# A change to a kernel

A Trainium2 kernel in raw Bass. Each change is traced through the code before it is run; then its result is given, and at the end why.

## The inputs

From the reference program:

~~~python
kernel_name = 'mk_gnn_preln_d4_gnn_r8_39b5a3'
~~~

The reference program's inputs, by name, type and shape:

~~~text
x: float32 [6250, 128]
src: int32 [106250]
dst: int32 [106250]
edge_attr_128: float32 [106250, 128]
edge_attr_128_n2: float32 [106250, 128]
edge_weight: float32 [106250]
L0_gnn_Wl1: float32 [128, 128]
L0_gnn_bl1: float32 [128]
L0_gnn_Wr1: float32 [128, 128]
L0_gnn_br1: float32 [128]
L0_gnn_att1: float32 [8, 16]
L0_gnn_bias1: float32 [128]
L0_gnn_Wl2: float32 [128, 64]
L0_gnn_bl2: float32 [64]
L0_gnn_Wr2: float32 [128, 64]
L0_gnn_br2: float32 [64]
L0_gnn_att2: float32 [1, 64]
L0_gnn_bias2: float32 [64]
L0_gnn_Wlin: float32 [64, 128]
L0_gnn_blin: float32 [128]
L1_gnn_W: float32 [128, 128]
L1_gnn_b: float32 [128]
L1_gnn_ln_gamma: float32 [128]
L1_gnn_ln_beta: float32 [128]
L2_gnn_W1: float32 [128, 128]
L2_gnn_b1: float32 [128]
L2_gnn_W2: float32 [128, 128]
L2_gnn_b2: float32 [128]
L2_gnn_g1: float32 [128]
L2_gnn_be1: float32 [128]
L2_gnn_W3: float32 [128, 128]
L2_gnn_b3: float32 [128]
L2_gnn_g2: float32 [128]
L2_gnn_be2: float32 [128]
L3_gnn_W_init: float32 [128, 128]
L3_gnn_W1: float32 [128, 128]
L3_gnn_b1: float32 [128]
L3_gnn_W2: float32 [128, 128]
L3_gnn_b2: float32 [128]
L3_gnn_W3: float32 [128, 128]
L3_gnn_b3: float32 [128]
~~~

## The kernel

This version passes the check below. Parts that the changes do not touch are left out, as marked.

~~~python
from contextlib import ExitStack
import numpy as np
import concourse.bass as bass
from concourse import mybir
ALU = mybir.AluOpType
ACT = mybir.ActivationFunctionType
F32 = mybir.dt.float32
I32 = mybir.dt.int32
BF16 = mybir.dt.bfloat16
AX_X = mybir.AxisListType.X
DVE = mybir.EngineType.DVE
PE = mybir.EngineType.PE
SP = mybir.EngineType.SP
POOL = mybir.EngineType.Pool
ACTE = mybir.EngineType.Activation
P = 128
N, D, E = 6250, 128, 106250
# ... lines 18 to 23 left out
GT = 4
RING = 4
DEEP = 12
# ... lines 27 to 31 left out
TILES = -(-((E + NB * (P - 1)) // P) // (GT * RING)) * GT * RING
GROUPS = TILES // GT
TCOL = -(-TILES // P)
TTAB = TCOL * P
# ... lines 36 to 38 left out
SLOPE = 0.2
NCH = 7
WMAX = D + 2 * H1 + 2
# ... lines 42 to 72 left out
        assert [s.num for s in self.pool] == list(self.ids)
# ... lines 74 to 91 left out
def wait(eng, sem, value):
    if not (isinstance(value, int) and value <= 0):
        eng.wait_ge(sem, value)
def pipeline(nc, pieces):
    most = max(late for _, late in pieces)
    def step(turn, u):
        for piece, late in pieces:
            slot = (u - late) % RING
            own = turn + (u - late - slot) // RING
            q = own * RING + slot
            if isinstance(q, int) and not 0 <= q < GROUPS:
                continue
            piece(q, slot, own)
    for t in range(GROUPS + most):
        step(t // RING, t % RING)
def gnn(nc, A, out):
    S = Sems(nc)
    ve, ac, pe, po, sp = nc.vector, nc.scalar, nc.tensor, nc.gpsimd, nc.sync
    with ExitStack() as ctx:
# ... lines 111 to 114 left out
        ident = sb("ident", [P, P])
        iota_row = sb("iota_row", [P, P])
        iota_col = sb("iota_col", [P, 1])
        ones = sb("ones", [P, P])
        real = sb("real", [P, P])
        before = sb("before", [P, P])
        beyond = sb("beyond", [P, GT, P])
        X = sb("X", [P, NB, D])
        ROOMS = sb("BUF", [P, 3 * NB, D])
        BUF = [ROOMS[:, i * NB:(i + 1) * NB, :] for i in range(3)]
        ACC = sb("ACC", [P, NB * WMAX])
        TABS = sb("TABS", [P, 8 * TTAB])
        LOCAL, WEIGHT, NEWSEG, KEY, TOTAL, LATER = (TABS[:, i * TTAB:(i + 1) * TTAB] for i in (0, 1, 3, 4, 5, 6))
# ... lines 128 to 136 left out
        attT = sb("attT", [P, H1])
# ... lines 138 to 143 left out
        G = sb("G", [P, RING, GT, D + H1])
        OH = sb("OH", [P, 2, GT, P])
# ... lines 146 to 148 left out
        bias = sb("bias", [P, D])
        gain = sb("gain", [P, D])
        att = sb("att", [P, D])
# ... lines 152 to 175 left out
        def psum(stack, name, shape):
            named[0] += 1
            return stack.enter_context(nc.psum_tensor(f"{name}_{named[0]}", shape, F32))
# ... lines 179 to 197 left out
        def wide(a, n=NB):
            return a.unsqueeze(1).broadcast_to([P, n, a.shape[1]])
# ... lines 200 to 377 left out
        def turned_round(number, starts):
# ... lines 379 to 397 left out
            for eng, kind, name, mine in ((sp, SP, "sync", range(0, CYCLE, 2)), (ac, ACTE, "scalar", range(1, CYCLE, 2))):
                at = first_block(eng, kind)
                settle(eng, name)
                for b in mine:
                    eng.dma_start(X[:, b, :], A["x"][bass.ds(at * P + b * P, P), :]).then_inc(S("x_loaded"), 16)
# ... lines 403 to 407 left out
        def tile_tables():
# ... lines 409 to 424 left out
            scaled = st[0][:, 40:40 + TCOL]
# ... lines 426 to 671 left out
        def dense(src, weight, dst, K=D, M=D, bias_of=None, scale=None, prepare=None, store=None,
# ... lines 673 to 681 left out
            with ExitStack() as ps:
# ... lines 683 to 719 left out
                def move(c, half):
# ... lines 721 to 730 left out
                    if store is not None:
                        sp.wait_ge(moved, c + 1)
                        settle(sp, "sync")
                        sp.dma_start(store.rearrange("(b p) d -> p b d", p=P)[:, at, :], to).then_inc(S("stored"), 16)
# ... lines 735 to 756 left out
                if store is not None:
                    sp.wait_ge(S("stored"), 16 * count)
            S.end_stage()
            begin()
        def two_dense(name, H, C, K, XL, XR, tab, rstd=None, blend=None):
            W = H * C
# ... lines 763 to 767 left out
            gap, inside = span[:, 0:H], span[:, H1:H1 + H]
# ... lines 769 to 773 left out
            with ExitStack() as ps:
# ... lines 775 to 779 left out
                def loads():
# ... lines 781 to 784 left out
                    sp.dma_start(att[:, 0:W], spread(A[f"L0_gnn_att{name}"].rearrange("h c -> (h c)"), W)
                                 ).then_inc(S("att"), 16)
                    sp.dma_start(attc[0:W, :], A[f"L0_gnn_att{name}"].rearrange("h (c a) -> (h c) a", a=1)
                                 ).then_inc(S("att"), 16)
                def store(c):
                    sp.wait_ge(S("moved"), 2 * c + 2)
                    settle(sp, "sync")
                    sp.dma_start(tab.rearrange("(b p) d -> p b d", p=P)[:, chunk(c)[1], :], XL[:, chunk(c)[1], :]
                                 ).then_inc(S("stored"), 16)
# ... lines 794 to 799 left out
                def mix(c):
# ... lines 801 to 811 left out
                    ve.tensor_tensor(m, m, wide(bias[:, 0:K], chunk(c)[0]), ALU.add).then_inc(S("mixed"), 1)
                def bend(c):
# ... lines 814 to 817 left out
                    ac.activation(POS[c % 2][:, 0:cols], MIX[c % 2][:, 0:cols], ACT.Relu).then_inc(S("bent"), 1)
# ... lines 819 to 830 left out
                def copy(c):
# ... lines 832 to 834 left out
                    ac.activation(XT[0:K, c % 2, 0:cols], tp[c % 2][0:K, 0:cols], ACT.Copy,
                                  bias=-1.0 if blend else 0.0).then_inc(S("copied"), 1)
# ... lines 837 to 859 left out
                def attention():
# ... lines 861 to 865 left out
                    ve.wait_ge(S("att"), 32)
# ... lines 867 to 902 left out
                sp.wait_ge(S("stored"), 16 * CHUNKS)
            S.end_stage()
        def meanwhile(row, width, steps):
            if row is not None:
                sp.dma_start(bias[:, 0:width], spread(row, width)).then_inc(S("row"), 16)
# ... lines 908 to 911 left out
        def blocks_of(engine, q):
            return nc.values_load_multi_w_load_instructions(
                BLOCK[0:1, bass.ds(q * GT, GT)], engines=(engine,), min_val=0, max_val=NB - 1,
                skip_runtime_bounds_check_because="a tile's block is a count of blocks, less one")[1]
# ... lines 916 to 926 left out
        def gathered(eng, q):
            eng.wait_ge(S(f"gathered{q % DEEP}"), 16 * GT * (q // DEEP + 1))
        def one_hot(tile, k, j, weighted=False):
# ... lines 930 to 992 left out
        def mixed_pass(xw, scale, result, ring_at, beside):
            meanwhile(*beside)
            RA = [at[:, r * CB * CB:(r + 1) * CB * CB, :].rearrange("p b d -> p (b d)") for at in ring_at for r in range(3)]
            R = G[:, :, :, :].rearrange("p r t d -> p (r t d)")[:, 0:RING * GT * D].rearrange(
# ... lines 997 to 1116 left out
        def three_passes(less_mean, rstd):
# ... lines 1118 to 1125 left out
            R = room[:, 0:deep_ring * GT * P].rearrange("p (r t d) -> p r t d", r=deep_ring, t=GT)
# ... lines 1127 to 1158 left out
            with ExitStack() as ps:
# ... lines 1160 to 1283 left out
                def hots(m):
# ... lines 1285 to 1287 left out
                    for j in range(GT):
                        last = one_hot(HOTS[m % 2], m % NEAR * GT, j, weighted=True)
                    last.then_inc(S("hot"), 1)
                def add_near(p, q):
                    m = p * NEAR + q
                    ve.wait_ge(S("near_summed"), m + 1)
                    blocks = blocks_of(DVE, q)
                    for j in range(GT):
                        at = rows[p][:, bass.ds(blocks[j], 1), :].rearrange("p a d -> p (a d)")
# ... lines 1297 to 1305 left out
                def finish(p, k):
# ... lines 1307 to 1312 left out
                    ve.tensor_tensor(t, rows[p][:, at, :].rearrange("p b d -> p (b d)"), DROW[m % 2][:, 0:blocks * P],
                                     ALU.mult).then_inc(S("scaled"), 1)
                    ve.wait_ge(S("scaled"), m + 1)
# ... lines 1316 to 1344 left out
                def copy_turned(c):
# ... lines 1346 to 1348 left out
                    ac.activation(XT[:, c % 2, 0:cols], turned[c % 2][:, 0:cols], ACT.Relu).then_inc(S("copied"), 1)
                def copy_hidden(c):
                    cols = chunk(c)[0] * P
                    ac.wait_ge(S("hidden"), c + 1)
                    ac.activation(HT[:, chunk(c)[2]], hidden[c % 2][:, 0:cols], ACT.Copy).then_inc(S("hidden_copied"), 1)
# ... lines 1354 to 1360 left out
                def store_rows(p, k):
# ... lines 1362 to 1366 left out
                def store_result(k):
# ... lines 1368 to 1370 left out
                    given = nc.values_load_multi_w_load_instructions(
                        GIVEN[0:1, b:b + len(whole)], engines=(ACTE,), min_val=0, max_val=CYCLE - 1,
                        skip_runtime_bounds_check_because="a block's place in the input")[1] if len(whole) else []
                    settle(ac, "scalar")
                    for i, to in zip(whole, given):
                        ac.dma_start(out[bass.ds(to * P, P), :], rows[2][:, i, :]).then_inc(S("stored"), 16)
                    if b + w == NB:
                        ac.dma_start(out[CYCLE * P:N, :], rows[2][0:LAST, CYCLE, :]).then_inc(S("stored"), 16)
                def shift_up(p, k):
# ... lines 1380 to 1383 left out
                    ac.activation(XT[:, m % 2, 0:cols], T[m % 2][:, 0:cols], ACT.Relu if p < 2 else ACT.Identity,
                                  bias=shifts[p]).then_inc(S("ready"), 1)
                def copy_loop(p, i):
# ... lines 1387 to 1389 left out
                    ac.activation(rows[p][:, at, :].rearrange("p b d -> p (b d)"), hidden[m % 2][:, 0:w * P], ACT.Copy
                                  ).then_inc(S("looped"), 1)
                def on_scalar():
                    load_dinv(0)
                    load_dinv(1)
                    for c in range(KS):
# ... lines 1396 to 1398 left out
                        if c >= 3:
                            store_rows(-1, c - 3)
                    copy_hidden(KS - 1)
                    for c in range(KS - 3, KS):
                        store_rows(-1, c)
                    for p in range(3):
                        for i in range(FREE_PARTS):
                            copy_loop(p, i)
                        for k in range(KS + 2):
# ... lines 1408 to 1410 left out
                            if k > 1 and p < 2:
                                store_rows(p, k - 2)
                            elif k > 1:
                                store_result(k - 2)
                    ac.wait_ge(S("stored"), 16 * NB)
# ... lines 1416 to 1422 left out
        def pair_pass(acc):
            PD, RD, HD, FREE = 10, 8, 6, 4
# ... lines 1425 to 1429 left out
            R = TABS[:, 3 * TTAB:3 * TTAB + RD * GT * D].rearrange("p (r t d) -> p r t d", r=RD, t=GT)
            four = G[:, :, :, :].rearrange("p r t d -> p (r t d)")[:, 0:4 * GT * P].rearrange(
                "p (r t e) -> p r t e", r=4, t=GT)
            HOTS = [four[:, i] for i in range(4)] + [OH[:, i] for i in range(2)]
            assert len(HOTS) == HD
# ... lines 1435 to 1439 left out
            with ExitStack() as ps:
                pre = [psum(ps, f"pre{i}", [P, GT, P]) for i in range(FREE)]
                sums = [psum(ps, f"sums{i}", [P, GT, P]) for i in range(FREE)]
                def gather_spots():
                    for g in range(SPOT_GROUPS):
                        wait(po, S("summed"), g - RD + 1)
                        settle(po, "pool")
                        for j in range(GT):
                            k = g * GT + j
                            po.indirect_dma_start(R[:, g % RD, j, :], None, table,
                                                  bass.IndirectOffsetOnAxis(ap=SPOT_SRC[:, k:k + 1], axis=0)
                                                  ).then_inc(S(f"gathered{g % RD}"), 16)
                def fetch_all(pairs):
                    cells = pairs.rearrange("(c p) d -> c p d", p=P)
                    for g in range(SPOT_GROUPS):
                        at = nc.values_load_multi_w_load_instructions(
                            START[0:1, bass.ds(g * GT, GT)], engines=(SP,), min_val=0, max_val=CELLS - 1,
# ... lines 1457 to 1459 left out
                        for j in range(GT):
                            sp.dma_start(PAIR[:, g % PD, j, :], cells[bass.ds(at[j], 1), :, :].rearrange("a p d -> p (a d)")
                                         ).then_inc(S(f"pair{g % PD}"), 16)
                def times_w(g, slot, turn):
# ... lines 1464 to 1466 left out
                    wait(pe, S("summed"), g - FREE + 1)
                    for j in range(GT):
                        m = pe.matmul(pre[g % FREE][:, j, :], PAIR[:, g % PD, j, 0:D], wmat[:, :], start=True, stop=True)
                    m.then_inc(S("pre_done"), 1)
                def sum_up(g, slot, turn):
# ... lines 1472 to 1476 left out
                    ve.tensor_tensor(rooms_of(g), pre[g % FREE][:, :, :], R[:, g % RD], ALU.add).then_inc(S("summed"), 1)
# ... lines 1478 to 1489 left out
                def hot(q, j):
                    if not 0 <= q < GROUPS:
                        return
                    if not j:
                        wait(ve, S("v_free"), q - HD + 1)
                    m = one_hot(HOTS[q % HD], q * GT, j)
                    if j == GT - 1:
                        m.then_inc(S("hot"), 1)
                def products(q, slot, turn):
                    rooms = nc.values_load_multi_w_load_instructions(
                        ROOM[0:1, bass.ds(q * GT, GT)], engines=(PE,), min_val=0, max_val=V_ROOMS - 1,
# ... lines 1501 to 1503 left out
                    wait(pe, S("added"), (q - FREE + 1) * GT)
                    for j in range(GT):
                        m = pe.matmul(sums[q % FREE][:, j, :], HOTS[q % HD][:, j, :],
                                      V[:, bass.ds(rooms[j], 1), :].rearrange("p a d -> p (a d)"), start=True, stop=True)
                    m.then_inc(S("v_free"), 1)
                def add_and_hots(u, slot, turn):
                    q = u - ADD_LATE
                    if q >= 0:
                        ve.wait_ge(S("v_free"), q + 1)
                        blocks = blocks_of(DVE, q)
                    for j in range(GT):
                        hot(u - BASE_LATE, j)
                        if q >= 0:
                            wait(ve, S("added"), q * GT + j)
                            at = acc[:, bass.ds(blocks[j], 1), :].rearrange("p a d -> p (a d)")
                            ve.tensor_tensor(at, at, sums[q % FREE][:, j, :], ALU.add).then_inc(S("added"), 1)
# ... lines 1520 to 1527 left out
                with sp.If(unsorted == 1):
                    fetch_all(pair_s)
                with sp.Else():
                    fetch_all(A["edge_pair"])
                gather_spots()
                for u in range(GROUPS + ADD_LATE):
                    for piece, late in ((times_w, 1), (sum_up, SUM_LATE), (gelu, SUM_LATE), (times_base, BASE_LATE),
                                        (products, PRODUCT_LATE)):
                        if piece is sum_up:
                            add_and_hots(u, 0, 0)
                        if 0 <= u - late < GROUPS:
                            piece(u - late, 0, 0)
                ve.wait_ge(S("added"), GROUPS * GT)
                sp.wait_ge(S("for_norms"), 16 * 8)
# ... lines 1542 to 1573 stand in the diff
                    wait(sp, S("oht"), q - 5)
                    settle(sp, "sync")
# ... lines 1576 to 1629 stand in the diff
                    n, g = q // 2, own[q // 2]
                    wait(sp, S("twins"), 2 * GT * (n - 1))
                    settle(sp, "sync")
                    rows = key_w[g * GT:(g + 1) * GT].rearrange("(a t) w e -> a t w e", a=1)
                    sp.dma_start(KEYS[:, n % 2], rows[:, :, 0].broadcast_to([P, GT, P])).then_inc(S(f"keys{n % 2}"), 16)
                    sp.dma_start(WROW[:, n % 2], rows[:, :, 1]).then_inc(S(f"keys{n % 2}"), 16)
                def spread_weights(q, slot, turn):
                    if q % 2 or q // 2 >= len(own):
# ... lines 1638 to 1645 stand in the diff
                    if q == 2 * len(own):
                        put_aside()
                    if q // 2 >= len(own):
                        return
                    n, g = q // 2, own[q // 2]
                    ve.wait_ge(S(f"keys{n % 2}"), 32 * (n // 2 + 1))
                    ve.wait_ge(S("wspread"), n + 1)
                    for j in range(GT // 2 * (q % 2), GT // 2 * (q % 2 + 1)):
# ... lines 1654 to 1660 stand in the diff
                                                later_mask[:, 0:GT - j, :], ALU.is_equal, ALU.mult,
                                                accum_out=LATER[:, k:k + 1]).then_inc(S("twins"), 1)
                def put_aside():
                    cols = slice(own[0] * GT, (own[-1] + 1) * GT)
                    ve.wait_ge(S("twins"), 2 * GT * len(own))
                    ve.scalar_tensor_tensor(LATER[:, cols], LOCAL[:, cols], float(P), LATER[:, cols],
                                            ALU.is_ge, ALU.add).then_inc(S("aside"), 1)
                    ve.wait_ge(S("aside"), 1)
                    ve.scalar_tensor_tensor(LATER[:, cols], LOCAL[:, cols], 0.0, LATER[:, cols],
                                            ALU.is_lt, ALU.add).then_inc(S("aside"), 1)
                    ve.wait_ge(S("aside"), 2)
                    done = 2
                    middle = (own[0] + own[-1] + 1) // 2
                    for s, e, i in ((own[0], middle, 0), (middle, own[-1] + 1, 1)):
                        ve.copy_predicated(PLACE[:, s * GT:e * GT].rearrange("p (g t) -> p g t", t=GT),
                                           LATER[:, s * GT:e * GT].bitcast(I32).rearrange("p (g t) -> p g t", t=GT),
                                           ASIDE[:, i * GT:(i + 1) * GT].unsqueeze(1).broadcast_to([P, e - s, GT])
                                           ).then_inc(S("aside"), 1)
                        done += 1
                    ve.wait_ge(S("aside"), done)
                def fill_one(q, slot, turn):
                    if q % 3 == 0 and units_left:
                        fill(1)
                    b = q - ONES_FROM
                    if half or not 0 <= b < HEAVY:
                        return
                    assert not units_left
                    if b == 0:
# ... lines 1689 to 1695 stand in the diff
                def store_rows(q, slot, turn):
# ... lines 1697 to 1721 stand in the diff
            L = TILES * H
            run = ACC[:, 0:L]
            opens, closes = (BUF[i][:, :, :].rearrange("p b d -> p (b d)").bitcast(BF16)[:, 0:L] for i in (2, 1))
            pieces = 5 if H > 1 else 2
            size, room = L // pieces, 3 * 512
            assert L % 2 == 0 and L % pieces == 0 and size <= room
            ends = st[0]
            row = st[1]
            begin()
            in_dram = head_d[0:P * L].rearrange("(c n) -> c n", c=P)
            W = H * C
            beside = BUF[2][:, :, :].rearrange("p b d -> p (b d)")[:, L // 2:]
            parts = -(-NB * W // beside.shape[1])
            def own_logits():
                most = -(-NB // parts)
                for low in range(0, NB, most):
# ... lines 1738 to 1740 left out
                    go(ve, lambda: ve.tensor_tensor(z, XL[:, at, :], XR[:, at, :], ALU.add))
                    go(ve, lambda: ve.scalar_tensor_tensor(z, z, SLOPE, z, ALU.mult, ALU.max))
                    go(ve, lambda: ve.tensor_tensor(z, z, wide(att[:, 0:W], n), ALU.mult))
                    go(ve, lambda: ve.tensor_reduce(self_l[:, at, :], z.rearrange("p b (h c) -> p b h c", h=H), AX_X, ALU.add))
# ... lines 1745 to 1762 left out
            def put_pens(pens):
                for n, (flip, full, k) in enumerate(turns):
# ... lines 1765 to 1771 left out
                    ac.activation(pens[:, n % 2, 0:size], given, ACT.Copy, **more).then_inc(S("pens"), 1)
            def carried(flip, lines):
                last = run[:, 0:1] if flip else run[:, L - 1:L]
                go(ve, lambda: ve.tensor_reduce(ends[:, 1:2], sums_of_pens[flip], AX_X, ALU.add))
# ... lines 1776 to 1778 left out
                for n in range(2):
                    go(pe, lambda: pe.matmul(lines[0:1, n * P:(n + 1) * P], ends[:, n:n + 1], ident[:, :],
# ... lines 1781 to 1793 left out
                go(pe, lambda: pe.matmul(lines[:, 2 * P:2 * P + 1], carry, ones[0:1, 0:1], start=True, stop=True))
# ... lines 1795 to 1822 left out
            with ExitStack() as ps:
                pens = psum(ps, "pens", [P, 2, room])
                lines = psum(ps, "lines", [P, 3 * P])
# ... lines 1826 to 1829 left out
        def gat_sums(acc, H, C, weights):
            W = H * C
            WA = W + 2 * H + weights
            WIDE = max(WA, D + 2 * H1)
            TH = GT * H
            RHS = BUF[2][:, :, :].rearrange("p b d -> p (b d)")[:, 0:RING * GT * WIDE].rearrange(
                "p (r t w) -> p r t w", r=RING, t=GT)
            at = -(-RING * GT * WIDE // P)
            HOT = BUF[2][:, at:at + RING * GT, :].rearrange("p (r t) d -> p r t d", r=RING)
            at += RING * GT
            MX = BUF[2][0:TH, at:at + RING, :]
            DIF = BUF[2][:, at + RING:at + 2 * RING, 0:TH].rearrange("p r (t h) -> p r t h", h=H)
            by_group = head_d[0:H * TILES * P].rearrange("(h g t e) -> g t h e", h=H, t=GT, e=P)
            whole, R, LOGIT = ring(W, H)
            with ExitStack() as ps:
                mcol = [psum(ps, f"mcol{i}", [P, 4 * P]) for i in range(2)]
                sums = [psum(ps, f"asum{i}", [P, GT, 2 * P]) for i in range(2)]
                adder = Adder(acc, sums, WA, "summed")
                def fetch_max(q, slot, turn):
                    wait(sp, S("mcol"), q - RING + 1)
                    settle(sp, "sync")
                    if H == 1:
                        sp.dma_start(MX[:, slot, :], by_group[q, :, 0, :]).then_inc(S(f"max{slot}"), 16)
                    else:
                        for t in range(GT):
                            sp.dma_start(MX[t * H:(t + 1) * H, slot, :], by_group[q, t]).then_inc(S(f"max{slot}"), 16)
                def fetch_rows(q, slot, turn):
                    wait(sp, S("rows"), 2 * (q - RING + 1))
                    settle(sp, "sync")
                    sp.dma_start(whole[:, slot, :], kept_d[bass.ds(q, 1), :, 0:GT * (W + H)]
                                 .rearrange("a p w -> p (a w)")).then_inc(S(f"got{slot}"), 16)
                def turn_max(q, slot, turn):
                    pe.wait_ge(S(f"max{slot}"), 16 * (1 if H == 1 else GT) * (turn + 1))
                    wait(pe, S("mfirst"), q - 1)
                    m = pe.matmul(mcol[slot % 2][:, 0:TH], MX[:, slot, :], ident[0:TH, 0:TH], start=True, stop=True)
# ... lines 1865 to 1867 left out
                def hots(q, slot, turn):
                    wait(ac, S("summed"), q - RING + 1)
                    for j in range(GT):
                        ac.activation(HOT[:, slot, j, :], iota_row[:, :], ACT.Abs, scale=-1.0,
                                      bias=LOCAL[:, bass.ds(q * GT + j, 1)]).then_inc(S("gap"), 1)
                def exps(q, slot, turn):
                    ac.wait_ge(S("dif"), q + 1)
                    ac.activation(RHS[:, slot, :, W:W + H], DIF[:, slot], ACT.Exp).then_inc(S("exp"), 1)
                    ac.wait_ge(S("gap"), (q + 1) * GT)
                    ac.activation(HOT[:, slot], HOT[:, slot], ACT.Relu, scale=-1.0, bias=1.0
                                  ).then_inc(S("hot"), 1)
                def weight_column(q, slot, turn):
                    if weights:
                        ve.tensor_copy(RHS[:, slot, :, W + 2 * H], WEIGHT[:, bass.ds(q * GT, GT)]
                                       ).then_inc(S("weighted"), 1)
                def less_max(q, slot, turn):
                    ve.wait_ge(S("mcol"), q + 1)
                    ve.wait_ge(S(f"got{slot}"), 16 * (turn + 1))
                    ve.tensor_tensor(DIF[:, slot], by_head(LOGIT[:, slot, :]), by_head(mcol[slot % 2][:, 0:TH]),
                                     ALU.subtract).then_inc(S("dif"), 1)
                def first_max(q, slot, turn):
                    ve.tensor_tensor(RHS[:, slot, :, W + H:W + 2 * H], by_head(mcol[slot % 2][:, 0:TH]),
                                     NEWSEG[:, bass.ds(q * GT, GT)].unsqueeze(2).broadcast_to([P, GT, H]), ALU.mult
                                     ).then_inc(S("mfirst"), 1)
                def rows(q, slot, part):
                    ve.wait_ge(S("exp"), q + 1)
                    half = slice(part * GT // 2, (part + 1) * GT // 2)
                    ve.tensor_tensor(RHS[:, slot, half, 0:W].rearrange("p t (h c) -> p t h c", h=H),
                                     R[:, slot, half, 0:W].rearrange("p t (h c) -> p t h c", h=H),
# ... lines 1897 to 1902 left out
                def products(q, slot, turn):
# ... lines 1904 to 1906 left out
                    if weights:
                        pe.wait_ge(S("weighted"), q + 1)
# ... lines 1909 to 1931 left out
                ve.memset(ACC[:, 0:NB * WA], 0.0).then_inc(S("cleared"), 1)
                if WIDE > WA:
                    ve.memset(RHS[:, :, :, WA:WIDE], 0.0).then_inc(S("padded"), 1)
                pipeline(nc, [(fetch_max, 0), (fetch_rows, 1), (turn_max, 2), (ve_step(less_max), 2),
# ... lines 1936 to 1938 left out
                ve.wait_ge(S("added"), GROUPS * GT)
            S.end_stage()
        def gat_layer(name, H, C, K, tab, XL, XR, rstd=None, blend=None):
            W = H * C
            half = int(name) - 1
            WA = W + 2 * H + half
            acc = ACC[:, 0:NB * WA].rearrange("p (b w) -> p b w", b=NB)
            self_l, m_e, m_all, c_e, c_s = (st[i][:, 0:NB * H].rearrange("p (b h) -> p b h", h=H)
                                            for i in (3, 0, 1, 2, 4))
            two_dense(name, H, C, K, XL, XR, tab, rstd, blend)
            gat_logits(tab, XR, H, C, half)
            merge(MERGES[half][1])
            edge_max(H, C, XL, XR, self_l)
# ... lines 1952 to 1954 left out
            sp.dma_start(bias[:, 0:W], spread(A[f"L0_gnn_bias{name}"], W)).then_inc(S("bias_row"), 16)
# ... lines 1956 to 1972 left out
        def into_layer_1(acc, c_e, c_s):
# ... lines 1974 to 1977 left out
            EXP2, POS2, JOIN, Z = ([room[:, 8 * half + (2 * i + n) * full:8 * half + (2 * i + n + 1) * full] for n in range(2)]
                                   for i in range(4))
            XT = OH[:, :, :, :].rearrange("p r t d -> p r (t d)")
            XT2 = G[:, :, :, :].rearrange("p r t d -> p r (t d)")
# ... lines 1982 to 1991 left out
            with ExitStack() as ps:
                tp = [psum(ps, f"tp{i}", [P, CB * P]) for i in range(2)]
                lin = [psum(ps, f"lin{i}", [P, CB * P]) for i in range(2)]
                tp2 = [psum(ps, f"tq{i}", [P, CB * P]) for i in range(2)]
                out_w = [psum(ps, f"out{i}", [P, CB, P]) for i in range(2)]
                def loads():
# ... lines 1998 to 2000 left out
                    sp.dma_start(att[:, :], spread(A["L1_gnn_ln_gamma"], D)).then_inc(S("for_layer_1"), 16)
                    sp.dma_start(wbias_l[:, :], spread(A["L1_gnn_ln_beta"], D)).then_inc(S("for_layer_1"), 16)
                def mix(c):
                    blocks, at = chunk(c)
                    wait(ve, S("bent"), 2 * (c - 1))
                    for j in range(blocks):
                        b = c * CB + j
                        part = MIX[c % 2][:, j * C2:(j + 1) * C2]
                        ve.scalar_tensor_tensor(part, acc[:, b, 0:C2], shares[0][:, b:b + 1], bias[:, 0:C2], ALU.mult, ALU.add
# ... lines 2010 to 2016 left out
                def bend(c):
# ... lines 2018 to 2021 left out
                    ac.activation(POS[c % 2][:, 0:cols], MIX[c % 2][:, 0:cols], ACT.Relu).then_inc(S("bent"), 1)
# ... lines 2023 to 2034 left out
                def copy(c):
# ... lines 2036 to 2038 left out
                    ac.activation(XT[0:C2, c % 2, 0:cols], tp[c % 2][0:C2, 0:cols], ACT.Copy, bias=-1.0).then_inc(S("copied"), 1)
# ... lines 2040 to 2046 left out
                def bend_again(c):
# ... lines 2048 to 2051 left out
                    ac.activation(POS2[c % 2][:, 0:cols], lin[c % 2][:, 0:cols], ACT.Relu).then_inc(S("bent_again"), 1)
# ... lines 2053 to 2084 left out
                def copy_again(c):
# ... lines 2086 to 2088 left out
                    ac.activation(XT2[:, c % 2, 0:cols], tp2[c % 2][:, 0:cols], ACT.Copy).then_inc(S("copied_again"), 1)
# ... lines 2090 to 2099 left out
                def scale(c):
                    at = chunk(c)[1]
                    ve.tensor_tensor(accn[:, at, :], B1[:, at, :], tall(var[:, at]), ALU.mult).then_inc(S("scaled"), 1)
                def store(c):
                    at = chunk(c)[1]
                    sp.wait_ge(S("scaled"), c + 1)
                    settle(sp, "sync")
                    sp.dma_start(table.rearrange("(b p) d -> p b d", p=P)[:, at, :], accn[:, at, :]).then_inc(S("stored"), 16)
# ... lines 2108 to 2156 left out
                sp.wait_ge(S("stored"), 16 * CHUNKS)
                sp.wait_ge(S("for_layer_1"), 32)
                end()
        def into_pair_pass():
# ... lines 2161 to 2163 left out
            Y, Z = ([room[:, (2 * i + n) * full:(2 * i + n + 1) * full] for n in range(2)] for i in range(2))
# ... lines 2165 to 2173 left out
            with ExitStack() as ps:
# ... lines 2175 to 2211 left out
                def copy(c):
# ... lines 2213 to 2215 left out
                    ac.activation(XT[:, c % 2, 0:cols], tp[c % 2][:, 0:cols], ACT.Copy).then_inc(S("copied"), 1)
# ... lines 2217 to 2222 left out
                def move(c):
                    blocks, at = chunk(c)
                    ac.wait_ge(S("product"), c + 1)
                    ac.activation(B1[:, at, :], out_w[c % 2][:, 0:blocks, :], ACT.Copy).then_inc(S("moved"), 1)
                def scale(c):
# ... lines 2228 to 2231 left out
                    m.then_inc(S("scaled"), 1)
                def store(c):
                    at = chunk(c)[1]
                    sp.wait_ge(S("scaled"), c + 1)
                    settle(sp, "sync")
                    sp.dma_start(table.rearrange("(b p) d -> p b d", p=P)[:, at, :], B1[:, at, :]).then_inc(S("stored"), 16)
# ... lines 2238 to 2266 left out
                sp.wait_ge(S("stored"), 16 * CHUNKS)
                end()
        def two_norms(rows, halves):
            XT = OH[:, :, :, :].rearrange("p r t d -> p r (t d)")
            Y = [b.rearrange("p b d -> p (b d)") for b in (B0, B1)]
            shift, gamma, beta = ([span[:, 3 * i + j:3 * i + j + 1] for i in range(2)] for j in range(3))
            parts = st[0][:, 0:6 * CHUNKS].rearrange("p (c n) -> p c n", c=CHUNKS)
            both, mean, var, less_mean = st[1][:, 0:2], st[1][:, 0:1], st[1][:, 1:2], st[1][:, 2:3]
# ... lines 2275 to 2277 left out
            with ExitStack() as ps:
# ... lines 2279 to 2316 left out
                def copy_turned(c):
# ... lines 2318 to 2320 left out
                    ac.activation(XT[:, c % 2, 0:cols], turned[c % 2][:, 0:cols], ACT.Copy).then_inc(S("copied"), 1)
# ... lines 2322 to 2358 left out
                def bend(i, c):
                    y = Y[i][:, chunk(c)[2]]
                    ac.activation(y, y, ACT.Gelu, scale=gamma[i], bias=beta[i]).then_inc(S("bent"), 1)
# ... lines 2362 to 2421 left out
EDGES = {"src": (0, TAIL, 0), "dst": (FRONT, TAIL, NPAD), "edge_weight": (0, TAIL, 0)}
TURNED = ["L2_gnn_W1", "L2_gnn_W2", "L2_gnn_W3"]
def kernel(**inputs):
# ... lines 2425 to 2431 left out
    for name, value in inputs.items():
# ... lines 2433 to 2438 left out
        if name in EDGES:
            front, tail, fill = EDGES[name]
# ... lines 2441 to 2447 left out
~~~

## The check

Each version is built for the chip and then run in the instruction-level simulator with its race detector on. The run must end, and the outputs must be finite and agree with the reference within bounds. A version can fail by a data race, a semaphore race, a deadlock, NaN or inf, wrong values, a read of memory that it has not written, or a refusal by the build. The simulator fills memory that was never written with NaN and refuses most reads of bytes that still belong to an earlier tile.

## Change 1, to the kernel above

~~~diff
--- before.py
+++ after.py
@@ -1542,32 +1542,36 @@
             S.end_stage()
         def gat_logits(tab, XR, H, C, half):
             W = H * C
-            area = BUF[2][:, :, :]
-            Z = area[0:W, 0:3 * GT, :].rearrange("p (r t) e -> p r (t e)", r=3)
-            LOC = area[:, 3 * GT:6 * GT, :].rearrange("p b e -> p (b e)").bitcast(BF16).rearrange(
-                "p (r t e) -> p r t e", r=6, t=GT)
-            KEYS = area[:, 6 * GT:8 * GT, :].rearrange("p (r t) d -> p r t d", r=2)
-            WROW = area[0:1, 8 * GT:10 * GT, :].rearrange("p (r t) d -> p r t d", r=2)
-            JUNK = area[:, 10 * GT:11 * GT + GT // 2, :].rearrange("p b d -> p (b d)").bitcast(BF16).rearrange(
-                "p (r t d) -> p r t d", r=3, t=GT)
             TH = GT * H
             runs = 1 if H == 1 else GT
-            LROW = area[0:TH, 12 * GT - 2:12 * GT + 1, :]
-            OHT = G[:, :, :, :].rearrange("p r t d -> p (r t d)")[:, 0:4 * GT * P].rearrange(
+            FREE, HD, LD = 4, 6, 6
+            LEAKY_LATE, TURN_LATE, ROWS_LATE = 5, 6, 9
+            area = BUF[2][:, :, :]
+            LOC = area[:, 0:3 * GT, :].rearrange("p b e -> p (b e)").bitcast(BF16).rearrange(
+                "p (r t e) -> p r t e", r=6, t=GT)
+            KEYS = area[:, 3 * GT:5 * GT, :].rearrange("p (r t) d -> p r t d", r=2)
+            WROW = area[0:1, 5 * GT:7 * GT, :].rearrange("p (r t) d -> p r t d", r=2)
+            JUNK = area[:, 7 * GT:8 * GT + GT // 2, :].rearrange("p b d -> p (b d)").bitcast(BF16).rearrange(
+                "p (r t d) -> p r t d", r=3, t=GT)
+            LROW = area[0:TH, 8 * GT + 2:8 * GT + 2 + LD, :]
+            SMALL = area[:, 10 * GT:12 * GT, :].rearrange("p b e -> p (b e)")[:, 0:2 * GT * W].rearrange(
+                "p (r x) -> p r x", r=2)
+            four = G[:, :, :, :].rearrange("p r t d -> p (r t d)")[:, 0:4 * GT * P].rearrange(
                 "p (r t e) -> p r t e", r=4, t=GT)
+            OHT = [four[:, i] for i in range(4)] + [OH[:, i] for i in range(2)]
+            assert len(OHT) == HD
             own = range(NEAR + SEGMENTS[half][0], NEAR + SEGMENTS[half][1])
             by_group = head_d[0:H * TILES * P].rearrange("(h g t e) -> g t h e", h=H, t=GT, e=P)
             whole = ACC[:, 0:DEEP * GT * (W + H)].rearrange("p (r x) -> p r x", r=DEEP)
             R = whole[:, :, 0:GT * W].rearrange("p r (t w) -> p r t w", t=GT)
             LOGIT = whole[:, :, GT * W:]
-            tail = ACC[:, DEEP * GT * (W + H):DEEP * GT * (W + H) + GT * W]
-            XRB = [OH[:, 0, :, 0:W], OH[:, 1, :, 0:W], tail.rearrange("p (t w) -> p t w", t=GT)]
+            weighted = ACC[:, DEEP * GT * (W + H):DEEP * GT * (W + H) + GT * W].rearrange("p (t w) -> p t w", t=GT)
             with ExitStack() as ps:
-                picked = [psum(ps, f"picked{i}", [P, GT * P]) for i in range(4)]
-                both = [psum(ps, f"lcol{i}", [P, 4 * P]) for i in range(2)]
-                lcol, lrow = ([b[:, i * 2 * P:(i + 1) * 2 * P] for b in both] for i in range(2))
+                picked = [psum(ps, f"picked{i}", [P, GT * P]) for i in range(FREE)]
+                lrows = psum(ps, "lrow", [P, 4 * P])
+                lrow = [lrows[:, i * P:(i + 1) * P] for i in range(4)]
                 later_mask = psum(ps, "later_mask", [P, GT, P])
-                wspread = psum(ps, "wspread", [P, GT, P])
+                wspread = [psum(ps, f"wspread{i}", [P, GT, P]) for i in range(2)]
                 def gather_rows(q, slot, turn):
                     gather(tab, R, W, q, lambda: wait(po, S(f"kept{q % DEEP}"), 16 * (q // DEEP)))
                 def fetch_locals(q, slot, turn):
@@ -1576,54 +1580,51 @@
                     sp.dma_start(LOC[:, q % 6], local_d[q * GT:(q + 1) * GT].rearrange("(a t) e -> a t e", a=1)
                                  .broadcast_to([P, GT, P])).then_inc(S(f"locals{q % 6}"), 16)
                 def turned_hots(q, slot, turn):
-                    ve.wait_ge(S(f"locals{q % 6}"), 16 * (q // 6 + 1))
-                    wait(ve, S("picked"), q - 3)
-                    ve.tensor_scalar(OHT[:, slot], LOC[:, q % 6], iota_col[:, 0:1], None, ALU.is_equal
-                                     ).then_inc(S("oht"), 1)
-                def copy_blocks(q, slot, turn):
-                    wait(ac, S("picked"), q - 2)
-                    blocks = blocks_of(ACTE, q)
-                    for j in range(GT):
-                        m = ac.activation(XRB[q % 3][:, j, :], XR[:, bass.ds(blocks[j], 1), 0:W].rearrange(
-                            "p a d -> p (a d)"), ACT.Copy)
-                    m.then_inc(S("blocks"), 1)
+                    ac.wait_ge(S(f"locals{q % 6}"), 16 * (q // 6 + 1))
+                    wait(ac, S("picked"), q - HD + 1)
+                    ac.activation(OHT[q % HD], LOC[:, q % 6], ACT.Abs, scale=-1.0, bias=iota_col[:, 0:1]
+                                  ).then_inc(S("gap"), 1)
+                    ac.wait_ge(S("gap"), q + 1)
+                    ac.activation(OHT[q % HD], OHT[q % HD], ACT.Relu, scale=-1.0, bias=1.0).then_inc(S("oht"), 1)
                 def pick(q, slot, turn):
-                    wait(pe, S("leaky"), q - 3)
+                    blocks = blocks_of(PE, q)
+                    wait(pe, S("weighed"), q - FREE + 1)
                     pe.wait_ge(S("oht"), q + 1)
-                    pe.wait_ge(S("blocks"), q + 1)
                     gathered(pe, q)
                     for j in range(GT):
-                        z = picked[slot][0:W, j * P:(j + 1) * P]
-                        pe.matmul(z, XRB[q % 3][:, j, :], OHT[:, slot, j, :], start=True, stop=False)
-                        m = pe.matmul(z, R[:, q % DEEP, j, :], ident[:, :], start=False, stop=True)
+                        z = picked[q % FREE][:, j * W:(j + 1) * W]
+                        pe.matmul(z, OHT[q % HD][:, j, :], XR[:, bass.ds(blocks[j], 1), 0:W].rearrange("p a d -> p (a d)"),
+                                  start=True, stop=False)
+                        m = pe.matmul(z, ident[:, :], R[:, q % DEEP, j, :], start=False, stop=True)
                     m.then_inc(S("picked"), 1)
                 def scale_down(q, slot, turn):
                     ac.wait_ge(S("picked"), q + 1)
-                    wait(ac, S("weighed"), q - 2)
-                    ac.activation(Z[:, q % 3], picked[slot][0:W, :], ACT.Copy, scale=SLOPE).then_inc(S("scaled"), 1)
+                    wait(ac, S("leaky"), q - 1)
+                    ac.activation(SMALL[:, q % 2], picked[q % FREE][:, 0:GT * W], ACT.Copy, scale=SLOPE
+                                  ).then_inc(S("scaled"), 1)
                 def leaky(q, slot, turn):
-                    z = Z[:, q % 3]
+                    z = picked[q % FREE][:, 0:GT * W]
                     ve.wait_ge(S("scaled"), q + 1)
-                    ve.tensor_tensor(z, z, picked[slot][0:W, :], ALU.max).then_inc(S("leaky"), 1)
+                    ve.tensor_tensor(z, z, SMALL[:, q % 2], ALU.max).then_inc(S("leaky"), 1)
                 def weigh(q, slot, turn):
-                    pe.wait_ge(S("leaky"), q + 1)
-                    wait(pe, S("lcopied"), q - 1)
-                    for j in range(GT):
-                        m = pe.matmul(lcol[slot % 2][:, j * H:(j + 1) * H], Z[:, q % 3, j * P:(j + 1) * P], attT[0:W, 0:H],
-                                      start=True, stop=True)
-                    m.then_inc(S("weighed"), 1)
-                def copy_logits(q, slot, turn):
-                    ac.wait_ge(S("weighed"), q + 1)
-                    ac.activation(LOGIT[:, q % DEEP, :], lcol[slot % 2][:, 0:TH], ACT.Copy).then_inc(S("logit"), 1)
+                    ve.wait_ge(S("leaky"), q + 1)
+                    wait(ve, S("logits"), q)
+                    ve.tensor_tensor(weighted, picked[q % FREE][:, 0:GT * W].rearrange("p (t w) -> p t w", t=GT),
+                                     wide(att[:, 0:W], GT), ALU.mult).then_inc(S("weighed"), 1)
+                def add_up(q, slot, turn):
+                    ve.wait_ge(S("weighed"), q + 1)
+                    wait(ve, S(f"kept{q % DEEP}"), 16 * (q // DEEP))
+                    ve.tensor_reduce(LOGIT[:, q % DEEP, :], weighted.rearrange("p t (h c) -> p (t h) c", h=H), AX_X, ALU.add
+                                     ).then_inc(S("logits"), 1)
                 def turn_logits(q, slot, turn):
-                    pe.wait_ge(S("logit"), q + 1)
-                    wait(pe, S("lcopied"), q - 1)
-                    m = pe.matmul(lrow[slot % 2][0:TH, 0:P], LOGIT[:, q % DEEP, :], ident[:, :], start=True, stop=True)
-                    m.then_inc(S("lrow"), 1)
+                    pe.wait_ge(S("logits"), q + 1)
+                    wait(pe, S("lcopied"), q - 3)
+                    pe.matmul(lrow[q % 4][0:TH, 0:P], LOGIT[:, q % DEEP, :], ident[:, :], start=True, stop=True
+                              ).then_inc(S("lrow"), 1)
                 def copy_rows(q, slot, turn):
                     ac.wait_ge(S("lrow"), q + 1)
-                    wait(ac, S(f"stored{q % 3}"), 16 * runs * (q // 3))
-                    ac.activation(LROW[:, q % 3, :], lrow[slot % 2][0:TH, 0:P], ACT.Copy).then_inc(S("lcopied"), 1)
+                    wait(ac, S(f"stored{q % LD}"), 16 * runs * (q // LD))
+                    ac.activation(LROW[:, q % LD, :], lrow[q % 4][0:TH, 0:P], ACT.Copy).then_inc(S("lcopied"), 1)
                 def fetch_keys(q, slot, turn):
                     if q % 2 or q // 2 >= len(own):
                         return
@@ -1638,8 +1639,8 @@
                         return
                     n = q // 2
                     pe.wait_ge(S(f"keys{n % 2}"), 32 * (n // 2 + 1))
-                    wait(pe, S("twins"), 2 * GT * n)
-                    pe.matmul(wspread[:, :, :].rearrange("p t e -> p (t e)"), ones[0:1, :],
+                    wait(pe, S("twins"), 2 * GT * (n - 1))
+                    pe.matmul(wspread[n % 2][:, :, :].rearrange("p t e -> p (t e)"), ones[0:1, :],
                               WROW[:, n % 2].rearrange("p t e -> p (t e)"), start=True, stop=True
                               ).then_inc(S("wspread"), 1)
                 def twins(q, slot, turn):
@@ -1654,7 +1655,7 @@
                         k, at = g * GT + j, 2 * (n * GT + j)
                         wait(ve, S("twins"), at - 2)
                         ve.scalar_tensor_tensor(JUNK[:, at % 3, 0:j + 1, :], KEYS[:, n % 2, 0:j + 1, :], KEY[:, k:k + 1],
-                                                wspread[:, 0:j + 1, :], ALU.is_equal, ALU.mult,
+                                                wspread[n % 2][:, 0:j + 1, :], ALU.is_equal, ALU.mult,
                                                 accum_out=TOTAL[:, k:k + 1]).then_inc(S("twins"), 1)
                         wait(ve, S("twins"), at - 1)
                         ve.scalar_tensor_tensor(JUNK[:, (at + 1) % 3, j:GT, :], KEYS[:, n % 2, j:GT, :], KEY[:, k:k + 1],
@@ -1689,7 +1690,7 @@
                         ac.wait_ge(filled, 16 * (len(UNIT_LIST) + 1))
                     ac.dma_start(adj[b // CB, :, LIGHT + b, b % CB * P:(b % CB + 1) * P], ident[:, :]).then_inc(filled, 16)
                 def keep(q, slot, turn):
-                    sp.wait_ge(S("logit"), q + 1)
+                    sp.wait_ge(S("logits"), q + 1)
                     settle(sp, "sync")
                     sp.dma_start(kept_d[bass.ds(q, 1), :, 0:GT * (W + H)].rearrange("a p w -> p (a w)"),
                                  whole[:, q % DEEP, :]).then_inc(S(f"kept{q % DEEP}"), 16)
@@ -1697,25 +1698,26 @@
                     sp.wait_ge(S("lcopied"), q + 1)
                     settle(sp, "sync")
                     if H == 1:
-                        sp.dma_start(by_group[q, :, 0, :], LROW[:, q % 3, :]).then_inc(S(f"stored{q % 3}"), 16)
+                        sp.dma_start(by_group[q, :, 0, :], LROW[:, q % LD, :]).then_inc(S(f"stored{q % LD}"), 16)
                     else:
                         for t in range(GT):
-                            sp.dma_start(by_group[q, t], LROW[t * H:(t + 1) * H, q % 3, :]
-                                         ).then_inc(S(f"stored{q % 3}"), 16)
+                            sp.dma_start(by_group[q, t], LROW[t * H:(t + 1) * H, q % LD, :]
+                                         ).then_inc(S(f"stored{q % LD}"), 16)
                 ve.tensor_copy(later_mask[:, :, :], beyond[:, :, :]).then_inc(S("masked"), 1)
                 ve.wait_ge(S("masked"), 1)
                 if not half:
                     places_in_adjacency()
-                pipeline(nc, [(gather_rows, 0), (fetch_locals, 0), (fetch_keys, 2), (fill_one, 0), (copy_blocks, 0),
-                              (turned_hots, 1), (pick, 1), (scale_down, 2), (leaky, 3), (twins, 4), (weigh, 4), (copy_logits, 4),
-                              (turn_logits, 5), (spread_weights, 3), (copy_rows, 5), (keep, 5), (store_rows, 6)])
+                pipeline(nc, [(gather_rows, 0), (fetch_locals, 0), (fetch_keys, 2), (fill_one, 0), (turned_hots, 1),
+                              (pick, 2), (scale_down, LEAKY_LATE), (leaky, LEAKY_LATE), (weigh, LEAKY_LATE), (add_up, LEAKY_LATE), (twins, 5),
+                              (turn_logits, TURN_LATE), (spread_weights, 3), (copy_rows, ROWS_LATE), (keep, TURN_LATE),
+                              (store_rows, ROWS_LATE + 1)])
                 po.wait_ge(S("aside"), 4)
                 po.wait_ge(filled, 16 * (len(UNIT_LIST) + 1 + HEAVY))
                 merge(MERGES[half][0])
                 for s in range(DEEP):
                     sp.wait_ge(S(f"kept{s}"), 16 * (-(-(GROUPS - s) // DEEP)))
-                for s in range(3):
-                    sp.wait_ge(S(f"stored{s}"), 16 * runs * (-(-(GROUPS - s) // 3)))
+                for s in range(LD):
+                    sp.wait_ge(S(f"stored{s}"), 16 * runs * (-(-(GROUPS - s) // LD)))
             S.end_stage()
         def edge_max(H, C, XL, XR, self_l):
             chunks = P // H
~~~

### Trace

1. The diff, in order.
 - Layout: LOC, KEYS, WROW, JUNK, LROW (now 6 slots) move inside BUF[2]. SMALL is new. Z is gone. OHT becomes 6 slots (4 in G, 2 in OH). XRB is replaced by a direct read of XR, and `weighted` takes the old tail of ACC.
 - PSUM: 4 `picked`, one `lrows` holding four 128-column slots, `later_mask`, 2 `wspread`.
 - turned_hots moves from DVE to ACT (Abs, Relu, semaphore "gap"). copy_blocks goes.
 - pick swaps operands. scale_down, leaky, weigh and add_up work edge by row, with semaphores "weighed" and "logits".
 - turn_logits and copy_rows use `lrow[q % 4]` and LROW `q % LD`. spread_weights and twins use two wspread banks.
 - keep waits "logits". store_rows, the pipeline lags and the last waits change.

2. SBUF areas, GT = 4, in blocks of 128 fp32. LOC 0:12 holds 3072 bf16 = 6·4·128. KEYS is 12:20, WROW 20:28, JUNK 28:34 (1536 bf16 = 3·512), LROW 34:40, SMALL 40:48. SMALL needs 8W ≤ 1024, true for W ≤ 128. NB must cover 6250/128, so 49, and 48 fits. No two areas overlap.

3. PSUM space: 4 + 1 + 1 + 2 = 8 banks, each 512 fp32. `GT * W` ≤ 512 keeps picked in one bank. The space is exactly full and legal.

4. One-hots. Do Abs and Relu give the same matrix as is_equal? relu(1 − |iota − loc|) is 1 on equality and 0 for other integers. Relu in place waits `gap` ≥ q+1. For q = 6, slot 0 waits picked ≥ 1, so pick(0) has read it. LOC slot 0 is refilled at q = 6 after oht ≥ 1, after both ACT operations of q = 0. Closed.

5. pick. Out is [edge, w]: OHT[node, edge] as stationary times XR[node, w], plus ident times R. Each `start=True` clears bits across the bank, but the previous j's pair has finished, so its data stay. Bank q%4 waits weighed ≥ q−3; at q = 4 that is weigh(0), the last reader. XR was already read in this stage by the removed copy. BLOCK is now loaded on PE, in the form that pair_pass uses for ROOM; no write of it appears in this stage.

6. leaky. ACT writes SMALL[q%2] after leaky ≥ q−1, so leaky(q−2) has read it. DVE waits scaled ≥ q+1 before overwriting picked, so ACT's read is over. One PSUM input and an fp32 PSUM output are legal for DVE. `weigh` waits leaky ≥ q+1 and logits ≥ q, so `weighted` is free. att[:, 0:W] was loaded in two_dense, where DVE waited att ≥ 32; its (h c) order matches. The reduce gives column t·H+h, the layout of by_head.

7. LOGIT reuse. Can add_up(12) overwrite slot 0 while PE still reads it in turn_logits(0)? pick(12) stands on PE at step 14, turn_logits(0) at step 6, and the Trainium skill (TensorE page) says matmuls complete in program order. add_up(12) descends from picked ≥ 13. It also waits kept0 ≥ 16, so the DMA read is over. Closed.

8. Keys and wspread. For n = 2, spread_weights waits twins ≥ 8, all of n = 0, before reusing bank 0. KEYS reuse also needs 2·GT·(n−1). fetch_keys(2n) at step 2n+2 waits on twins(2n−3) at DVE step 2n+2. That depends on scale_down(2n−3) and SP work issued earlier, so no cycle.

9. lrow. All four slots are 128-column slices of the one tensor `lrows`, 512 fp32, one bank. PE writes partitions 0:TH, ACT reads the same partitions. `wait(pe, S("lcopied"), q - 3)` proves only copy_rows(q−4) is over. Take q = 10: turn_logits(10) waits lcopied ≥ 7 and logits ≥ 11. copy_rows(7), (8), (9) may be outstanding.

10. Does another chain order turn_logits(10) against copy_rows(7)? PE reaches it at step 16. logits ≥ 11 implies scale_down(10), ACT step 15, and that precedes copy_rows(6) in the same step. copy_rows(7) stands at ACT step 16, after turned_hots(15) (picked ≥ 10) and scale_down(11) (picked ≥ 12, leaky ≥ 10). pick(11) was issued on PE at step 13, before turn_logits(10). copy_rows(7) itself waits lrow ≥ 8 only. Neither implies the other: PE can write columns 256:384 of the bank while ACT reads columns 384:512.

11. Bytes differ, so no value is overwritten. The Trainium skill's PSUM page says a TensorE write and a ScalarE read in one bank and quadrant collide even at disjoint columns. The removed code kept its parity banks exclusive: weigh and turn_logits both waited lcopied ≥ q−1, and turn_logits waited for copy_logits of its own group. The new count drops that.

12. Start and end. At q = 0..3 PE has no wait on lcopied, while copy_rows(0) starts at ACT step 9, beside turn_logits(3) at PE step 9. So the overlap is possible from the first trips. With about 220 groups it recurs to the tail; in the last steps turn_logits is finished and only copies remain.

13. Ends and counts. LROW slot q%6 waits stored ≥ 16·runs·(q//6), and the final loop sums ceil((GROUPS−s)/6) per slot. keep waits logits ≥ q+1, which descends from gathered. Three further stored semaphores and "gap" are taken while "blocks" goes; the pool size is in lines left out.

14. Weighing. Values, shapes, spaces and slot reuse close. The one open place is the shared `lrows` bank, PE write against ACT read, unordered from q = 3 on. It does not depend on values, and no wait covers it. The forecast is a race of the PSUM bank kind; the doubt is whether the detector judges by bank or by bytes.

Verdict before the run: it fails with a data race (chance of passing: 37 in 100).

### Result

The version failed with a data race.

~~~text
PsumBankConflict: PSUM bank conflict (core 0): Activation READ(lrow_20) and the earlier PE WRITE(lrow_20) both use PSUM bank 4, partitions 0-31, and nothing orders them: the earlier instruction is PE instruction #270 and engine Activation is only synchronized with PE instructions through #261.
Prior Instruction I-2672 :  PE Matmult wait:S[pool26]>=2 out=[dt.float32@lrow_20_set+128:[[512, 32], [1, 128]]] in=[dt.float32@ident_set:[[128, 128], [1, 128]], dt.float32@ACC_set+1056:[[7154, 128], [1, 32]]] start_tensor_calc=True stop_tensor_calc=True tile_size=(128, 32) tile_position=(0, 0)  update:S[pool29]++1
Current Instruction I-2883 : ACT Activation wait:S[pool29]>=1 out=[dt.float32@BUF_set+16896:[[18816, 32], [1, 128]]] in=[dt.float32@lrow_20_set:[[512, 32], [1, 128]], 0, 1, 0] func=ActivationFunctionType.Copy  update:S[pool28]++1
~~~

## Trying a fix

Steps 9 to 11 found it: PE's `turn_logits(1)` (#270) writes `lrow_20` at +128 while Activation's `copy_rows(0)`, synchronized only through #261, reads offset 0. Both use bank 4, partitions 0-31. Counting `lcopied` to `q - 3` is the fault; the repair must order each write after every earlier copy.

~~~diff
--- before.py
+++ after.py
@@ -1619,5 +1619,5 @@
                 def turn_logits(q, slot, turn):
                     pe.wait_ge(S("logits"), q + 1)
-                    wait(pe, S("lcopied"), q - 3)
+                    wait(pe, S("lcopied"), q)
                     pe.matmul(lrow[q % 4][0:TH, 0:P], LOGIT[:, q % DEEP, :], ident[:, :], start=True, stop=True
                               ).then_inc(S("lrow"), 1)
~~~

Now `turn_logits(q)` follows `copy_rows(q - 1)`, and `copy_rows(q)` already follows its product, so the bank alternates. The new risk is a deadlock: PE at step q+6 awaits ACT at step q+8. There `scale_down(q + 3)` needs `pick(q + 4)`, issued on PE just before the wait, and `leaky(q + 1)`; `turned_hots(q + 7)` needs only older products. No cycle appears and no space changes. A hidden second fault remains the main doubt. Chance of passing: 87 in 100.

The patched version passed the check.

The pass confirms that alternating writes and copies in the bank cures the fault without deadlock; the patched version was not run on a chip. It gives up up to three outstanding copies, so four slots buy no overlap. "must order each write after every earlier copy" is too strong: separate quadrants would serve, and so would separate banks if some were freed, since all eight are taken. `scale_down(q + 3)` needs `pick(q + 3)`, not `pick(q + 4)`; `turned_hots(q + 7)` needs `locals` too, not "only older products".

## Why change 1 failed

The deciding rule is in the message: a TensorE write and a ScalarE read in one bank and quadrant conflict when nothing orders them, here even at disjoint columns; the Trainium skill's PSUM page says that such accesses collide when they overlap. Before the change, `slot % 2` alternated two banks, and `weigh` and `turn_logits` waited for `lcopied` ≥ q−1. A chip would be harmed when the two accesses overlap in time (not run).

The trace in hindsight. The forecast was right, and by the real cause. Steps 9 to 11 decided it. One detail of step 10 is false: copy_rows(7) does not wait for `lrow` ≥ 8 only, since it also waits for `stored1` ≥ 16·runs. That wait reaches back only to an older store and orders nothing against turn_logits(10), so the conclusion of step 10 stands.

Step 14 dates the open place too late with "unordered from q = 3 on": the first unordered write is turn_logits(1), at PE step 7, against copy_rows(0) at ACT step 9.

The result settles step 14's doubt: the detector judges by bank and partitions, not by bytes. Step 13 left the semaphore pool size to left-out lines; the failing version got past the build. Step 5's unchanged BLOCK also rests partly on left-out lines; the patched version, which keeps that read, passed.

To carry over. When ring slots of a PSUM tile that two engines access are packed as column slices of one bank, check that every access by one engine is ordered against the other engine's accesses to all the slots, or that the slots lie in different 32-partition quadrants.
